# A change to a kernel

A Trainium2 kernel in raw Bass. Each change is traced through the code before it is run; then its result is given, and at the end why.

## The inputs

The reference program's inputs, by name, type and shape:

~~~text
L0_attn_x: float32 [2, 1024, 256]
L0_attn_W_K: float32 [16, 128, 256]
L0_attn_W_Q: float32 [16, 128, 256]
L0_attn_W_V: float32 [16, 128, 256]
L0_attn_W_O: float32 [256, 2048]
L0_ffn_router_weight: float32 [32, 256]
L0_ffn_e_score_correction_bias: float32 [32]
L0_ffn_gate_proj: float32 [32, 128, 256]
L0_ffn_up_proj: float32 [32, 128, 256]
L0_ffn_down_proj: float32 [32, 256, 128]
L0_ffn_shared_gate: float32 [256, 256]
L0_ffn_shared_up: float32 [256, 256]
L0_ffn_shared_down: float32 [256, 256]
~~~

## The kernel

This version passes the check below. Parts that the changes do not touch are left out, as marked.

~~~python
import concourse.bass as bass
import numpy as np
from concourse import mybir
from contextlib import ExitStack
F32 = mybir.dt.float32
F32R = mybir.dt.float32r
BF16 = mybir.dt.bfloat16
ALU = mybir.AluOpType
ACT = mybir.ActivationFunctionType
AX = mybir.AxisListType
P = 128
B, S, D = 2, 1024, 256
H, DH = 16, 128
E, I, SI = 32, 128, 256
G, TOPG, TOPK = 8, 4, 8
# ... lines 16 to 19 left out
ND = D // P
NT = S // P
NQ = 512
NC = S // NQ
# ... lines 24 to 29 stand in the diff
V1.7 X5 T2.2 R2.0 W1.0 R2.1 W1.1 V2.0 V2.1 V2.2 T2.3 X6 V2.3 R2.2 R2.3 W2.0 W2.1 X7 T3.0 T3.1
R3.0 R3.1 X8 V3.0 T3.2 V3.1 T3.3 X9 T3.4 V3.2 T3.5 V3.3 T3.6 V3.4 T3.7 R3.2 V3.5 V3.6 V3.7 X10
R3.3 W3.0 W3.1 X11
"""
START = """
# ... lines 35 to 59 left out
PROJ = [(1, "q", 0), (1, "k", 0), (1, "q", 1), (1, "k", 1),
        (0, "q", 0), (0, "k", 0), (0, "q", 1), (0, "k", 1)] + [(None, "v", n) for n in range(NT // 2)]
NX = len(PROJ)
X_OWN = 4
# ... lines 64 to 68 left out
TILES = 96
PT = TILES // 2
WORD = 16
BIG = 16384.0
RING, WC = 8, 6 * D
WH = WC // 2
GU = 2 * ND * I
PRE = 4
NS = B * NT
# ... lines 78 to 85 stand in the diff
            return what, b, g
        g -= n
def is_rows(g):
    return NT <= g < NT + B * PT
def step_items(n):
    result = [("A", n + 2, 0)] * (n + 2 < NTASK) + [("C", n, 0)]
    return result + [("E", n + 4, 0)] * is_rows(n + 4) + [("B", n + 1, 0)] * (n + 1 < NTASK)
def after_attention():
# ... lines 94 to 100 stand in the diff
        for at in (1, 3) if n < 12 else (2,):
            if extra:
                step.insert(at, extra.pop(0))
        result += step
# ... lines 105 to 119 stand in the diff
        result.insert((n + 1) * len(order) // (len(extra) + 1), item)
    return result
# ... lines 122 to 128 stand in the diff
    count = {"TW": 0, "V": 0, "XYLMQJZ": 0}
    for kind, k, n in order:
        group = next((g for g in count if kind in g), None)
        yield kind, k, n, count.get(group)
        if group:
            count[group] += 1
def count_of(order, what):
    return next(m for *item, m in walk(order) if tuple(item) == what)
# ... lines 137 to 139 left out
    return sum(kind in "XYLMQJZ" for kind, _, _ in order)
def runs():
    result, x_before = [], uses(START)
    for first, end, order in [(0, PAIRS - 1, PAIR), (PAIRS - 1, PAIRS, MIDDLE), (PAIRS, PAIRS + 1, ROUTE),
                              (PAIRS + 1, PAIRS + 2, SLOTS), (PAIRS + 2, PAIRS + 3, DISPATCH),
                              (PAIRS + 3, NP - 1, PAIR),
                              (NP - 1, NP, LAST)]:
# ... lines 147 to 152 left out
    for first, end, order, x_before in RUNS:
# ... lines 154 to 162 left out
def gathered(i):
    return i % NT, i // NT
# ... lines 165 to 170 left out
        build(nc, ctx, x, w_a, w_b, w_o, router, bias, experts, out)
def build(nc, ctx, x, w_a, w_b, w_o, router, bias, experts, out):
    def sb(name, shape, dt=F32, until=ctx):
        return until.enter_context(nc.sbuf_tensor(name, shape, dt))
# ... lines 175 to 181 stand in the diff
    xT_lo = sb("xT_lo", [P, ND, B * S], F32R)
# ... lines 183 to 189 stand in the diff
    raw_a, a_hi, a_lo = sb("raw_a", [P, 1024]), sb("a_hi", [P, 1024], F32R), sb("a_lo", [P, 1024], F32R)
    raw_b, b_hi, b_lo = sb("raw_b", [P, 512]), sb("b_hi", [P, 512], F32R), sb("b_lo", [P, 512], F32R)
    raw_o = sb("raw_o", [P, 2, D])
    o_hi = [sb(f"o_hi{a}", [P, D], F32R) for a in range(2)]
    o_lo = [sb(f"o_lo{a}", [P, D], F32R) for a in range(2)]
# ... lines 195 to 197 left out
    row_sum, inv_sum = sb("row_sum", [P, NC, BC]), sb("inv_sum", [P, NC, BC])
    rw, bias_bc = sb("router_w", [P, ND, E]), sb("bias_bc", [P, E])
    rw_hi, rw_lo = sb("router_hi", [P, ND, E], F32R), sb("router_lo", [P, ND, E], F32R)
    earlier = sb("earlier", [P, G, G])
# ... lines 202 to 218 stand in the diff
    bits = sb("bits", [1, TILES // WORD])
    ends = [sb(f"ends{b}", [1, E], mybir.dt.int32) for b in range(B)]
    expT_b1, counts_b1 = raw_a[0:E, :], raw_b[:, 0:(NT + 1) * E]
    worst_by, worst = raw_b[0:NT * TOPK, 288:288 + P], raw_b[0:NT * TOPK, 416:417]
    worst_row, worst_of = raw_b[0:1, 424:424 + NT * TOPK], raw_b[0:1, 488:488 + TOPK]
    with ExitStack() as attention:
# ... lines 225 to 234 left out
        k_hi = [sb(f"k_hi{a}", [P, S], F32R, attention) for a in range(2)]
        k_lo = [sb(f"k_lo{a}", [P, S], F32R, attention) for a in range(2)]
    with ExitStack() as routing:
        room_b0 = [sb(f"room{n}", [P, S], F32, routing) for n in range(3)]
        counts_b0 = sb("counts", [P, (NT + 1) * E], F32, routing)
        expT_b0 = sb("expT", [E, S], F32, routing)
    ring_cols = sb("ring", [P, RING * WC], F32R)
    ring = [ring_cols[:, n * WC:(n + 1) * WC] for n in range(RING)]
# ... lines 243 to 251 stand in the diff
    yq = [sb(f"yq{n}", [P, 4 * D])[:, :] for n in range(YQ)]
    rooms = [[r[:, :] for r in room_b0], [r[:, :] for r in room_b1]]
    rank_parts = [[rooms[b][1][:, n * NQ:(n + 1) * NQ].rearrange("p (t g h) -> p t g h", g=G, h=G)
                   for n in range(2)] for b in range(B)]
    expT, counts = [expT_b0[:, :], expT_b1], [counts_b0[:, :], counts_b1]
    thr_int = slots[0][:, 0, 0:NT]
    ps_s = [ctx.enter_context(nc.psum_tensor(f"ps_s{n}", [P, S], F32)) for n in range(2)]
# ... lines 259 to 261 left out
    ps_gu = [ps_s[n][:, 0:NQ] for n in range(2)]
# ... lines 263 to 265 left out
    s_const, s_load = sem("const"), [sem(f"load{n}") for n in range(B * NT // 2)]
    s_in, s_router = sem("in"), sem("router")
    s_raw_a, s_raw_b = sem("raw_a"), sem("raw_b")
    s_raw_o = [sem(f"raw_o{a}") for a in range(2)]
    s_stats, s_pow, s_apply = sem("stats"), sem("pow"), sem("apply")
    s_a, s_b, s_v1 = sem("split_a"), sem("split_b"), sem("split_v1")
    s_o = [sem(f"split_o{a}") for a in range(2)]
    s_pool = sem("pool_hi")
    s_scores, s_max, s_exp = sem("scores"), sem("max"), sem("exp")
    s_bank, s_hi, s_bank_free = sem("bank"), sem("pT_hi"), sem("bank_free")
    s_pv = sem("pv")
    s_x, s_x_hi, s_x_free = sem("x"), sem("x_hi"), sem("x_free")
    s_z_hi, s_z_lo = sem("z_hi"), sem("z_lo")
    s_inv = sem("inv_sum")
    s_route, s_seen, s_slots, s_tables = sem("route"), sem("seen"), sem("slots"), sem("tables")
    s_zeroed, s_xs = sem("zeroed"), [[sem("xs0")], [sem(f"xs1_{n}") for n in range(FLYING)]]
    s_raw, s_pre = [sem(f"raw{n}") for n in range(2)], sem("pre_split")
    s_ws = [sem(f"ws{n}") for n in range(2)]
    s_ring, s_w = [sem(f"ring{n}") for n in range(RING)], sem("weights")
    s_xq, s_xT, s_xs_hi, s_xs_lo = [sem(f"xq{n}") for n in range(2)], sem("xT"), sem("xs_hi"), sem("xs_lo")
    s_gu, s_silu, s_h = sem("gu"), sem("silu"), sem("h")
# ... lines 287 to 293 stand in the diff
    WS0 = 16
    CONSTS = 25 + WORD
    X_SCORES = [X0 + x_before + count_of(order, ("M", b, 0)) + 1
                for b, (order, x_before) in enumerate([(ROUTE, X_ROUTE), (LAST, X_LAST)])]
# ... lines 298 to 300 left out
    X_TOKENS = X0 + X_LAST + count_of(LAST, ("Y", 2 * NC - 1, ND - 1)) + 1
# ... lines 302 to 305 left out
    def _(sp):
# ... lines 307 to 311 left out
        sp.dma_start(rw[:, :, :], router).then_inc(s_in, 16)
        sp.dma_start(bias_bc[:, :], bias.partition_broadcast(P)).then_inc(s_in, 16)
        for n in range(2):
            sp.dma_start(raw[n][:, :], experts[n]).then_inc(s_raw[n], 16)
            sp.sem_inc(s_ws[n], WS0)
        sp.wait_ge(s_const, CONSTS)
        def store_split(e, p, k, last):
            sp.wait_ge(s_pre, p * PRE + k + 1)
            sp.dma_start(ws[e], split_to[k % 2][:, :].bitcast(F32)).then_inc(s_ws[k % 2], 16)
            if not last:
                sp.dma_start(raw[k % 2][:, :], experts[e + 2]).then_inc(s_raw[k % 2], 16)
        def pair(p, now, then, count):
            sp.wait_ge(s_a, 2 * (p + 1))
            if then is not None:
                sp.dma_start(raw_a[:, :], w_a[then]).then_inc(s_raw_a, 16)
            if count:
                store_split(p * PRE, p, 0, False)
            sp.wait_ge(s_o[1], p + O0)
            sp.dma_start(raw_o[:, 1, :], w_o[now * 2 + 1]).then_inc(s_raw_o[1], 16)
            for k in range(1, 3) if count else ():
                store_split(p * PRE + k, p, k, False)
            sp.wait_ge(s_b, p + 1)
            if then is not None:
                sp.dma_start(raw_b[:, :], w_b[then]).then_inc(s_raw_b, 16)
            sp.wait_ge(s_o[0], p + 1)
            if then is not None:
                sp.dma_start(raw_o[:, 0, :], w_o[then * 2]).then_inc(s_raw_o[0], 16)
            for k in range(3, count):
                store_split(p * PRE + k, p, k, count > PRE and k >= count - 2)
# ... lines 341 to 347 stand in the diff
        pair(PAIRS - 1, PAIRS - 1, 0, PRE + 2)
        with sp.Fori(0, PAIRS - 1) as i:
            pair(PAIRS + i, i, i + 1, 0)
        pair(NP - 1, PAIRS - 1, None, 0)
        def relay(idx):
            sp.wait_ge(s_ring[idx % RING], 16 * (idx // RING) + 16)
            sp.sem_inc(s_w, 1)
        def again(place):
            slot = (1 - place) % RING
            loads = sum(idx % RING == slot for idx in range(2 + E))
            sp.wait_ge(s_ring[slot], 16 * (loads + place // RING))
            sp.sem_inc(s_w, 1)
        def load(slot, which):
            sp.dma_start(ring[slot].bitcast(F32), ws[which]).then_inc(s_ring[slot], 16)
        def until_done(b, e):
            until = sp.value_load(ends[b][0:1, e:e + 1], min_val=0, max_val=TILES)
            sp.wait_ge(s_y, until + y_done(b, 0))
        for idx in range(2 + E):
            if idx == 0:
                sp.wait_ge(s_tables, 1)
            elif idx == 3:
                sp.wait_ge(s_pv, PV0 + NP * TRS)
            elif RING <= idx < RING + 2:
                sp.wait_ge(s_y, y_done(0, 0))
# ... lines 372 to 377 left out
        for place in range(RING, E):
            if place == RING:
                sp.wait_ge(s_tables, 2)
# ... lines 381 to 384 left out
        for n in range(2):
            until_done(1, E - 1 - (E + n - RING))
            load((1 - E - n) % RING, E + n)
            again(E + n - 1)
# ... lines 389 to 396 stand in the diff
            sp.wait_ge(s_out[b], 16 * NT // 2)
        for n in range(YQ):
            sp.wait_ge(s_ys[n], 16 * B * PT // 2 // YQ)
    @block.gpsimd
    def _(pool):
        pool.memset(ident[:, :], 0.0).then_inc(s_const, 1)
        pool.memset(neg_half[:, :], -0.5).then_inc(s_const, 1)
        pool.memset(zero[:, :], 0.0).then_inc(s_const, 1)
        pool.memset(ident_bf[:, :], 0.0).then_inc(s_const, 1)
        pool.memset(causal[:, :], 0.0).then_inc(s_const, 1)
        pool.wait_ge(s_const, 5)
        for m in (ident, ident_bf):
            pool.affine_select(out=m[:, :], in_=m[:, :], compare_op=ALU.not_equal, fill=1.0,
                               base=0, pattern=[[-1, P]], channel_multiplier=1).then_inc(s_const, 1)
        pool.affine_select(out=causal[:, :], in_=causal[:, :], compare_op=ALU.is_ge, fill=MASKED,
                           base=0, pattern=[[-1, P]], channel_multiplier=1).then_inc(s_const, 1)
        pool.sem_inc(s_o[1], O0)
        def split(hi, lo, src, count, done):
            pool.tensor_tensor(hi, src, zero[:, 0:1].to_broadcast([P, src.shape[-1]]),
                               ALU.add).then_inc(s_pool, 1)
            pool.wait_ge(s_pool, count + 1)
            pool.tensor_tensor(lo, src, hi.bitcast(F32), ALU.subtract).then_inc(done, 1)
        def power(q):
            pool.wait_ge(s_stats, (q + 1) * STATS)
            pool.tensor_tensor(inv[:, q % 2, :], var[:, q % 2, :],
                               neg_half[:, 0:1].to_broadcast([P, BC]), ALU.pow).then_inc(s_pow, 1)
        def split_a(count):
            for part in range(2):
                at = slice(part * 512, (part + 1) * 512)
# ... lines 426 to 428 left out
        pool.wait_ge(s_apply, APPLY - BC)
# ... lines 430 to 433 left out
        pool.wait_ge(s_raw_o[0], 16)
        split(o_hi[0][:, :], o_lo[0][:, :], raw_o[:, 0, :], 3, s_o[0])
        pool.wait_ge(s_in, 32)
# ... lines 437 to 443 stand in the diff
        pool.memset(below[:, :, :], 1.0).then_inc(s_const, 1)
        pool.memset(earlier[:, :, :], 1.0).then_inc(s_const, 1)
        pool.memset(gain[:, :], 0.0).then_inc(s_const, 1)
        for i in range(WORD):
            pool.memset(bit[:, :].rearrange("p (w i) -> p w i", i=WORD)[:, :, i],
                        float(2 ** (4 + i)) if i else 0.0).then_inc(s_const, 1)
        pool.iota(number_int, pattern=[[1, TILES]], base=0, channel_multiplier=0).then_inc(s_const, 1)
        pool.iota(thr_int, pattern=[[P, NT]], base=0, channel_multiplier=0).then_inc(s_const, 1)
        pool.wait_ge(s_const, 18 + 1 + WORD)
        pool.tensor_copy(number[:, :], number_int).then_inc(s_const, 1)
        pool.tensor_copy(thr[:, 1:], thr_int[:, 1:]).then_inc(s_const, 1)
        pool.memset(thr[:, 0:1], -1.0).then_inc(s_const, 1)
        pool.affine_select(out=tri[:, :], in_=tri[:, :], compare_op=ALU.is_gt, fill=0.0,
                           base=0, pattern=[[1, P]], channel_multiplier=-1).then_inc(s_const, 1)
        pool.affine_select(out=below[:, :, :], in_=below[:, :, :], compare_op=ALU.is_gt, fill=0.0,
                           base=0, pattern=[[1, E], [-1, E]], channel_multiplier=0).then_inc(s_const, 1)
        pool.affine_select(out=earlier[:, :, :], in_=earlier[:, :, :], compare_op=ALU.is_gt, fill=0.0,
                           base=0, pattern=[[1, G], [-1, G]], channel_multiplier=0).then_inc(s_const, 1)
# ... lines 462 to 482 left out
        def pair(b, p, order, x_before):
# ... lines 484 to 509 left out
            if dispatching:
                if p == PAIRS + 3:
                    pool.wait_ge(s_slots, 1)
                    pool.wait_ge(s_zeroed, 16 * (B + 1) * PAIRS)
                paced_scatters(p, range(1, 4), 0)
            pool.wait_ge(s_raw_b, 16 * p + 32)
            pool.wait_ge(s_x, x_before + count_of(order, ("X", X_OWN - 1, 0)) + 1)
# ... lines 517 to 527 left out
                    pre_split(p, k, n)
                    n += 1
        each_pair(pool, pair, PAIRS + 3)
        power(6)
# ... lines 532 to 541 stand in the diff
                pool.wait_ge(s_xs[1][i % FLYING], 16 * (i // FLYING))
# ... lines 543 to 553 stand in the diff
                pool.wait_ge(s_ys[n], (((quad + (YQ - n)) >> 2) + PT // 2 // YQ) * 16)
# ... lines 555 to 561 stand in the diff
        pe.sem_inc(s_pv, PV0)
        pe.wait_ge(s_const, 8)
        def three(to, w_hi, w_lo, m_hi, m_lo, start, stop):
            pe.matmul(to, w_hi, m_hi, start=start, stop=False)
            pe.matmul(to, w_hi, m_lo, start=False, stop=False)
            return pe.matmul(to, w_lo, m_hi, start=False, stop=stop)
        def transpose_xn(q, d, bank):
            for t in range(BC):
                pe.wait_ge(s_apply, (q + 1) * APPLY - BC + t + 1)
                last = pe.transpose(bank[:, t * P:(t + 1) * P],
                                    xn[:, q % NC * BC + t, d * P:(d + 1) * P], ident[:, :])
            last.then_inc(s_x, 1)
        def project(b, n, bank, weights):
            a, what, part = PROJ[n]
# ... lines 576 to 581 left out
            if what == "v":
                for j in range(2):
                    t = b * S + (2 * part + j) * P
                    for d in range(ND):
                        m = slice(512 + d * 2 * DH, 512 + (d + 1) * 2 * DH)
                        last = three(bank[:, j * 2 * DH:(j + 1) * 2 * DH],
                                     xT_hi[:, d, t:t + P], xT_lo[:, d, t:t + P],
                                     w_hi[:, m], w_lo[:, m], d == 0, d == ND - 1)
            else:
                at = 0 if what == "q" else ND * DH
                t = b * S + part * NQ
                for d in range(ND):
                    w = slice(at + d * DH, at + (d + 1) * DH)
                    last = three(bank[:, :], w_hi[:, w], w_lo[:, w], xT_hi[:, d, t:t + NQ],
                                 xT_lo[:, d, t:t + NQ], d == 0, d == ND - 1)
            last.then_inc(s_x, 1)
        def scores(a, r, row, x_need):
# ... lines 599 to 601 left out
            to = ps_s[r % 2]
            for k0 in range(0, width(r), NQ):
                k1 = max(min(width(r), k0 + NQ), k0 + 2 * P)
                diagonal = k0 <= r * P < k1
                last = three(to[:, k0:k1], q_hi[a][:, q], q_lo[a][:, q], k_hi[a][:, k0:k1],
                             k_lo[a][:, k0:k1], True, not diagonal)
                if diagonal:
                    last = pe.matmul(to[:, r * P:(r + 1) * P], ident_bf[:, :], causal[:, :],
                                     start=False, stop=True)
            last.then_inc(s_scores, 1)
        def transpose(c, n, bank, use, rows):
            pe.wait_ge(s_bank_free, use + BANK0 - 1)
            pe.wait_ge(s_exp, rows + EXP0)
            for j in range(max(n - c * BC, 0), BC):
                last = pe.transpose(bank[:, j * P:(j + 1) * P], prob[c][:, j, n * P:(n + 1) * P],
# ... lines 617 to 628 left out
        def project_out(a, n, bank, use, chunk, weights):
# ... lines 630 to 632 left out
            for j in range(2):
                q = slice((2 * n + j) * P, (2 * n + j + 1) * P)
                last = three(bank[:, j * D:(j + 1) * D], z_hi[:, q], z_lo[:, q],
# ... lines 636 to 654 left out
        def logits(b, c, to):
            at = slice(b * S + c * NQ, b * S + (c + 1) * NQ)
            for d in range(ND):
                last = three(to[0:E, :], rw_hi[:, d, :], rw_lo[:, d, :], xT_hi[:, d, at],
                             xT_lo[:, d, at], d == 0, d == ND - 1)
            last.then_inc(s_x, 1)
        def transpose_scores(to, b):
            for t in range(NT):
                last = pe.transpose(to[:, t * E:(t + 1) * E], expT[b][:, t * P:(t + 1) * P],
# ... lines 664 to 684 left out
        def gate_up(g):
            what, b, i = task(g)
# ... lines 687 to 690 left out
            if what == "s":
# ... lines 692 to 696 left out
                at = slice(b * S + i * P, b * S + (i + 1) * P)
                rows = [[(xT_hi[:, d, at], xT_lo[:, d, at]) for d in range(ND)]] * 2
            else:
# ... lines 700 to 702 left out
                at = [(e + 2 if b == 0 else e * (RING - 1) + E + 1) & (RING - 1) for e in (first, second)]
# ... lines 704 to 707 left out
                rows = [[(xs_hi[g % 2][:, c], xs_lo[g % 2][:, c]) for c in cut] for cut in cuts]
            for j in range(2):
                hi, lo = [weights[g][j][:, at:at + GU].rearrange("p (m d i) -> p d m i", m=2, d=ND)
                          for at in (0, WH)]
                to = ps_gu[g % 2][:, j * 2 * I:(j + 1) * 2 * I].rearrange("p (m i) -> p m i", m=2)
                for d in range(ND):
                    last = three(to, *rows[j][d], hi[:, d], lo[:, d], d == 0, d == ND - 1)
            last.then_inc(s_gu, 1)
        def transpose_rows(g):
            _, b, i = task(g)
# ... lines 718 to 721 left out
            for j in range(2):
                for d in range(ND):
                    at = (j * ND + d) * P
                    last = pe.transpose(ps_xT[u % 2][:, at:at + P],
                                        xq[u // 2 % 2][:, u % 2 * 2 + j, d * P:(d + 1) * P], ident[:, :])
            last.then_inc(s_xT, 1)
        def transpose_h(g):
# ... lines 729 to 733 left out
            for j in range(2):
                last = pe.transpose(ps_hT[:, j * I:(j + 1) * I], h[g % 2][:, j * I:(j + 1) * I], ident[:, :])
            last.then_inc(s_hT, 1)
        def y_free(g):
            if g < 2:
                return
            what, b, i = task(g - 2)
# ... lines 741 to 744 left out
        def down(g):
            what, _, _ = task(g)
# ... lines 747 to 752 left out
            for j in range(2):
                at = slice(j * I, (j + 1) * I)
                w = weights[g][j]
                hi, lo = w[:, GU:WH], w[:, WH + GU:]
                to = ps_y[g % 2][:, 0:D] if what == "s" else ps_y[g % 2][:, j * D:(j + 1) * D]
                last = three(to, hT_hi[g % 2][:, at], hT_lo[g % 2][:, at], hi, lo,
# ... lines 759 to 764 left out
        def moe(kind, g):
            if kind == "A":
                gate_up(g)
            elif kind == "B":
                transpose_h(g)
            elif kind == "C":
                down(g)
            elif kind == "E":
                transpose_rows(g)
        for kind, k, n, m in walk(START):
# ... lines 775 to 779 left out
            elif kind == "X":
                half = 1 if PROJ[k][1] != "v" and PROJ[k][2] == 1 or k >= X_OWN + 6 else 0
# ... lines 782 to 814 left out
        for kind, g, _ in tail_items():
            moe(kind, g)
    @block.scalar
    def _(act):
# ... lines 819 to 826 left out
        def project(n, bank, use):
            a, what, part = PROJ[n]
# ... lines 829 to 846 left out
        def attend(kind, k, n, m, p):
# ... lines 848 to 852 left out
            elif kind == "T":
# ... lines 854 to 857 left out
                to = pL_hi[:, P:] if j == BC - 1 else pT_hi[t % 3][:, j * P:]
# ... lines 859 to 874 left out
        def moe(kind, g):
            what, b, i = task(g)
            u = g - NT
            if kind == "A":
                act.wait_ge(s_gu, g + 1)
                act.activation(sg[g % 2].rearrange("p (j i) -> p j i", j=2),
                               ps_gu[g % 2].rearrange("p (j m i) -> p j m i", j=2, m=2)[:, :, 0],
                               ACT.Silu).then_inc(s_silu, 1)
                if g == 0:
                    for q in range(2):
                        load_rows(q)
            elif kind == "B":
                act.wait_ge(s_hT, g + 1)
                if g >= 2:
                    act.wait_ge(s_y, 2 * g - 2)
                act.activation(hT_hi[g % 2], ps_hT, ACT.Copy).then_inc(s_hT_hi, 1)
                if 2 <= u <= B * PT and u % 2 == 0:
                    store_rows(u // 2 - 1)
            elif kind == "C" and what == "m":
                act.wait_ge(s_y, 2 * g + 2)
                q = u // 2
                if q >= YQ and u % 2 == 0:
                    act.wait_ge(s_ys[q % YQ], 16 * (q // YQ))
                act.activation(yq[q % YQ][:, u % 2 * NQ:(u % 2 + 1) * NQ], ps_y[g % 2],
                               ACT.Copy).then_inc(s_y_out, 1)
            elif kind == "E":
                act.wait_ge(s_xT, u + 1)
# ... lines 902 to 907 stand in the diff
            if kind == "Y":
                xn_high(k, n, bank, m)
            elif kind == "X":
                project(k, bank, m)
            elif kind == "R":
                exponentials(n, n)
        def pair(_, p, order, x_before):
            for kind, k, n, m in walk(order):
# ... lines 916 to 923 left out
                elif kind == "M":
                    act.wait_ge(s_x, x_before + m + 1)
                    act.activation(flat(score), ps_x[:, 0:NT * E], ACT.Copy).then_inc(s_x_hi, 1)
# ... lines 927 to 929 left out
                elif kind == "J":
                    act.wait_ge(s_x, x_before + m + 1)
                    act.activation(worst_by, ps_x[0:NT * TOPK, 0:P], ACT.Copy).then_inc(s_x_hi, 1)
                elif kind == "Z":
                    act.wait_ge(s_x, x_before + m + 1)
                    act.activation(worst_row, ps_x[0:1, 0:NT * TOPK], ACT.Copy).then_inc(s_x_hi, 1)
                elif kind in "ABCE":
                    moe(kind, k)
                elif kind in "RTVW":
# ... lines 939 to 946 stand in the diff
        dve.sem_inc(s_x_free, X0)
        def norm(q, stage):
            k, tile = q % 2, q % (B * NC) * BC
            if stage < 2 and q < B * NC:
                dve.wait_ge(s_load[2 * q + stage], 16)
            if stage < 2:
                own = q * STATS
                for t in range(2 * stage, 2 * stage + 2):
                    dve.bn_stats(stats[:, k, t, :], acc[:, tile + t, :]).then_inc(s_stats, 1)
                if stage == 1:
                    dve.wait_ge(s_stats, own + BC)
                    for t in range(BC):
                        dve.bn_aggr(mv[:, k, t, :], stats[:, k, t, :]).then_inc(s_stats, 1)
                    dve.wait_ge(s_stats, own + 2 * BC)
                    dve.tensor_scalar(var[:, k, :], mv[:, k, :, 1], EPS, None,
                                      ALU.add).then_inc(s_stats, 1)
                return
            if stage == 2:
                own = q * APPLY
                dve.wait_ge(s_pow, q + 1)
                dve.tensor_tensor(tmp[:, k, :], inv[:, k, :], inv[:, k, :],
                                  ALU.mult).then_inc(s_apply, 1)
                dve.wait_ge(s_apply, own + 1)
                dve.tensor_tensor(tmp2[:, k, :], tmp[:, k, :], var[:, k, :],
                                  ALU.mult).then_inc(s_apply, 1)
                dve.wait_ge(s_apply, own + 2)
                dve.tensor_scalar(tmp[:, k, :], tmp2[:, k, :], -0.5, 1.5, ALU.mult, ALU.add)\
                    .then_inc(s_apply, 1)
                dve.wait_ge(s_apply, own + 3)
                dve.tensor_tensor(scale[:, k, :], inv[:, k, :], tmp[:, k, :],
# ... lines 977 to 983 stand in the diff
            dve.wait_ge(s_x_hi, use + 1)
            dve.tensor_tensor(xT_lo[:, d, at], bank[:, :], xT_hi[:, d, at].bitcast(F32),
                              ALU.subtract).then_inc(s_x_free, 1)
        def project(n, bank, use):
            a, what, part = PROJ[n]
            dve.wait_ge(s_x_hi, use + 1)
            if what == "v":
                src = bank[:, :].rearrange("p (t a h) -> p a t h", t=2, a=2)
                t = slice(2 * part, 2 * part + 2)
                dve.tensor_tensor(v_lo[0][:, t, :], src[:, 0], v_hi[0][:, t, :].bitcast(F32),
                                  ALU.subtract).then_inc(s_x_free, 1)
            elif what == "q":
                at = slice(part * NQ, (part + 1) * NQ)
                dve.scalar_tensor_tensor(q_lo[a][:, at], bank[:, :], DH ** -0.5,
                                         q_hi[a][:, at].bitcast(F32), ALU.mult,
                                         ALU.subtract).then_inc(s_x_free, 1)
            else:
                at = slice(part * NQ, (part + 1) * NQ)
                dve.tensor_tensor(k_lo[a][:, at], bank[:, :], k_hi[a][:, at].bitcast(F32),
                                  ALU.subtract).then_inc(s_x_free, 1)
        def maximum(r, row):
            dve.wait_ge(s_scores, row + 1)
            dve.tensor_reduce(neg_max[:, r:r + 1], ps_s[r % 2][:, 0:width(r)], AX.X, ALU.max,
                              negate=True).then_inc(s_max, 1)
        def attend(kind, k, n, m, b, p):
# ... lines 1009 to 1027 left out
            elif kind == "W":
                dve.wait_ge(s_bank, p * BANKED + m + 1)
                dve.wait_ge(s_inv, p * 4 + k + 1)
                for j in range(2):
                    q = 2 * n + j
                    to = acc[:, b * NT + c * BC + q, :]
                    last = dve.scalar_tensor_tensor(
# ... lines 1035 to 1038 left out
        def step(*instructions):
            nonlocal routed
            for instruction in instructions:
                instruction.then_inc(s_route, 1)
            routed += len(instructions)
        def ready():
            dve.wait_ge(s_route, routed)
        m4 = biased[:, :, :].rearrange("p t (g k) -> p t g k", k=E // G)
        def route(b, stage):
# ... lines 1048 to 1096 left out
            elif stage == 8:
                step(dve.tensor_scalar(chosen[:, :, :], taken[:, :, :], NEVER, None, ALU.is_equal))
                ready()
                step(dve.tensor_tensor(taken[:, :, :], chosen[:, :, :], score[:, :, :], ALU.mult))
                ready()
                step(dve.reduce_sum(total[:, :], taken[:, :, :], AX.X))
            elif stage == 9:
                step(dve.tensor_scalar(total[:, :], total[:, :], 1e-20, None, ALU.add))
                ready()
                step(dve.reciprocal(inv_total[:, :], total[:, :]))
# ... lines 1107 to 1113 stand in the diff
            room = rooms[b]
            rank_of = counts[b][:, 0:NT * E].rearrange("p (t e) -> p t e", e=E)
            key = room[2][:, 0:NT * E].rearrange("p (t e) -> p t e", e=E)
            wide = [r.rearrange("p (a e) -> p a e", e=E) for r in room]
            if stage == 0:
                for t in range(NT):
                    ready()
                    add = dve.tensor_tensor(seen[:, t + 1, :], seen[:, t, :], chosen[:, t, :], ALU.add)
                    if t < NT - 1:
                        step(add)
                add.then_inc(s_seen, 1)
# ... lines 1125 to 1135 left out
            elif stage == 4:
                step(dve.scalar_tensor_tensor(key, base[:, :].unsqueeze(1).to_broadcast([P, NT, E]),
                                              float(P), rank_of, ALU.mult, ALU.add))
                step(dve.tensor_copy(ends[b][:, :], end[0:1, :]))
            elif stage == 5:
                step(dve.tensor_scalar(key, key, -1.0, BIG, ALU.mult, ALU.add))
                ready()
                step(dve.tensor_tensor(key, key, chosen[:, :, :], ALU.mult))
            elif stage == 6:
                step(*[dve.max(best[:, t, :], key[:, t, :]) for t in range(NT)])
# ... lines 1146 to 1186 stand in the diff
                dve.wait_ge(*written[b, t])
            written[b, t] = signal, count
        def moe(kind, g):
            what, b, i = task(g)
            u = g - NT
            if kind == "A":
                dve.wait_ge(s_silu, g + 1)
# ... lines 1194 to 1202 stand in the diff
                                  ALU.subtract).then_inc(s_hT_lo, 1)
            elif kind == "C" and what == "s":
                if g == 0:
                    dve.wait_ge(s_bank_free, BANK0 + NP * BANKED)
                dve.wait_ge(s_y, 2 * g + 2)
                last_write(b, i, s_y_add, b * NT + i + 1)
                to = acc[:, b * NT + i, :]
                dve.tensor_tensor(to, ps_y[g % 2][:, 0:D], to, ALU.add).then_inc(s_y_add, 1)
            elif kind == "E":
# ... lines 1212 to 1225 stand in the diff
                norm(k, n)
            elif kind == "Y":
                xn_low(k, n, bank, m)
            elif kind == "X":
# ... lines 1230 to 1233 left out
        dve.wait_ge(s_const, CONSTS)
        def pair(b, p, order, x_before):
            for kind, k, n, m in walk(order):
                if kind == "N":
# ... lines 1238 to 1240 left out
                    if n == 2 and order is LAST and k == NC:
                        dve.wait_ge(s_xs[0][0], 16 * NT * TOPK)
# ... lines 1243 to 1247 left out
                elif kind == "L":
                    dve.wait_ge(s_x_hi, x_before + m + 1)
                    part = expT[k][:, n * NQ:(n + 1) * NQ]
# ... lines 1251 to 1264 left out
                elif kind == "J":
                    dve.wait_ge(s_x_hi, x_before + m + 1)
                    dve.tensor_reduce(worst, worst_by, AX.X, ALU.min).then_inc(s_x_free, 1)
                elif kind == "Z":
                    dve.wait_ge(s_x_hi, x_before + m + 1)
                    step(dve.tensor_reduce(worst_of, worst_row.rearrange("p (t k) -> p k t", k=TOPK),
                                           AX.X, ALU.min))
                    ready()
                    dve.tensor_scalar(need[:, :], worst_of, -1.0, BIG,
                                      ALU.mult, ALU.add).then_inc(s_x_free, 1)
                elif kind in "ABCE":
                    moe(kind, k)
# ... lines 1277 to 1287 stand in the diff
    def by_chunk(w):
        w = np.swapaxes(w, -1, -2)
        w = w.reshape(*w.shape[:-2], ND, P, w.shape[-1])
        return np.swapaxes(w, -3, -2)
    a = {k: np.asarray(v) for k, v in inputs.items()}
    wq, wk, wv = (by_chunk(a["L0_attn_W_" + n]) for n in "QKV")
    first = [w[0::2].reshape(PAIRS, P, ND * DH) for w in (wq, wk)]
# ... lines 1295 to 1300 left out
    up = by_chunk(np.concatenate([a["L0_ffn_up_proj"], shared(a["L0_ffn_shared_up"])]))
    down = np.concatenate([a["L0_ffn_down_proj"].transpose(0, 2, 1),
                           shared(a["L0_ffn_shared_down"].T)])
    arrays = {
# ... lines 1305 to 1310 left out
        "experts": np.concatenate([gate.reshape(EX, P, ND * I), up.reshape(EX, P, ND * I), down],
                                  axis=2),
# ... lines 1313 to 1321 left out
~~~

## The check

Each version is built for the chip and then run in the instruction-level simulator with its race detector on. The run must end, and the outputs must be finite and agree with the reference within bounds. A version can fail by a data race, a semaphore race, a deadlock, NaN or inf, wrong values, a read of memory that it has not written, or a refusal by the build. The simulator fills memory that was never written with NaN and refuses most reads of bytes that still belong to an earlier tile.

## Change 1, to the kernel above

~~~diff
--- before.py
+++ after.py
@@ -24,6 +24,7 @@
 BC = NQ // P
 PAIRS = H // 2
 EX = E + SI // I
+DX = D + E
 PAIR = """
 T0.0 T0.1 R0.0 X0 T0.2 V0.0 T0.3 V0.1 R0.1 X1 V0.2 V0.3 R0.2 R0.3 W0.0 W0.1 X2 T1.0 T1.1 R1.0
 R1.1 X3 T1.2 V1.0 T1.3 R1.2 V1.1 T1.4 V1.2 V1.3 T1.5 R1.3 V1.4 T1.6 T1.7 X4 V1.5 T2.0 V1.6 T2.1
@@ -78,8 +79,7 @@
 NTASK = NS + B * PT
 TASKS = [("s", 0, NT), ("m", 0, PT), ("m", 1, PT), ("s", 1, NT)]
 TAIL = 36
-COMBINE = NT + PT + 6
-YQ, GATHERS, FLYING = 4, 32, 4
+YQ, FLYING = 4, 4
 def task(g):
     for what, b, n in TASKS:
         if g < n:
@@ -94,7 +94,7 @@
     extra = items("N3.0 Y2.1 N3.1 N3.2 N3.3 Y3.0 Y3.1 L1.0 L1.1 M1")
     extra += [("G", 1, n) for n in range(10)] + [("K", 1, 0), ("Q", 1, 0)]
     extra += [("K", 1, n) for n in range(1, 7)] + [("J", 1, 0), ("Z", 1, 0)]
-    extra += [("K", 1, n) for n in range(7, 19)]
+    extra += [("K", 1, n) for n in range(7, 13)]
     result = [extra.pop(0), ("B", 0, 0)]
     for n in range(TAIL):
         step = step_items(n)
@@ -105,15 +105,7 @@
     assert not extra
     return result
 def tail_items():
-    result, late = [], [("F", 1, i) for i in range(NT * TOPK)]
-    for n in range(TAIL, NTASK):
-        result += step_items(n)
-        if n >= COMBINE and 2 * (n - COMBINE) < NT * TOPK:
-            result += [("F", 0, 2 * (n - COMBINE)), ("F", 0, 2 * (n - COMBINE) + 1)]
-        if n >= NT + B * PT:
-            result += late[:8]
-            del late[:8]
-    return result + late
+    return [item for n in range(TAIL, NTASK) for item in step_items(n)]
 def woven(order, extra):
     result = list(order)
     for n, item in reversed(list(enumerate(extra))):
@@ -122,7 +114,7 @@
 START, PAIR, MIDDLE = items(START), items(PAIR), items(MIDDLE)
 ROUTE, LAST = items(ROUTE), items(LAST) + after_attention()
 SLOTS = woven(PAIR, [("G", 0, n) for n in range(10)] + [("K", 0, 0), ("Q", 0, 0)])
-DISPATCH = woven(PAIR, [("K", 0, n) for n in range(1, 19)])
+DISPATCH = woven(PAIR, [("K", 0, n) for n in range(1, 13)])
 def flat(t):
     return t[:, :, :].rearrange("p a b -> p (a b)")
 def walk(order):
@@ -175,7 +167,7 @@
     def sem(name):
         return ctx.enter_context(nc.semaphore("s_" + name))
     ws = nc.dram_tensor("ws", [EX, P, WC], F32, kind="Internal").ap()
-    xs = [nc.dram_tensor(f"xs_{b}", [TILES * P, D], F32, kind="Internal").ap() for b in range(B)]
+    xs = [nc.dram_tensor(f"xs_{b}", [TILES * P, DX], F32, kind="Internal").ap() for b in range(B)]
     ys = [nc.dram_tensor(f"ys_{b}", [TILES * P, D], F32, kind="Internal").ap() for b in range(B)]
     acc = sb("acc", [P, B * NT, D])
     xT_hi = sb("xT_hi", [P, ND, B * S], F32R)
@@ -183,7 +175,7 @@
     ident, ident_bf = sb("ident", [P, P]), sb("ident_bf", [P, P], BF16)
     causal = sb("causal", [P, P], BF16)
     zero, neg_half = sb("zero", [P, 1]), sb("neg_half", [P, 1])
-    xn = sb("xn", [P, NT, D])
+    xn = sb("xn", [P, NT, DX])
     stats, mv = sb("stats", [P, 2, BC, 6]), sb("mv", [P, 2, BC, 2])
     var, inv = sb("var", [P, 2, BC]), sb("inv", [P, 2, BC])
     tmp, tmp2, scale = sb("tmp", [P, 2, BC]), sb("tmp2", [P, 2, BC]), sb("scale", [P, 2, BC])
@@ -202,17 +194,17 @@
     score, biased = sb("score", [P, NT, E]), sb("biased", [P, NT, E])
     pair_a, pair_b, group = sb("pair_a", [P, NT, G]), sb("pair_b", [P, NT, G]), sb("group", [P, NT, G])
     rank, kept = sb("rank", [P, NT, G]), sb("kept", [P, NT, G])
-    best, taken = sb("best", [P, NT, 8]), sb("taken", [P, NT, E])
+    best, blank = sb("best", [P, NT, 8]), sb("blank", [P, DX])
+    taken = blank[:, 0:NT * E].rearrange("p (t e) -> p t e", e=E)
     total, inv_total = sb("total", [P, NT]), sb("inv_total", [P, NT])
-    coeff = sb("coeff", [P, NT, E])
+    coeff = xn[:, :, D:]
     below, thr = sb("below", [P, E, E], BF16), sb("thr", [P, NT])
     tri, ones = sb("tri", [P, P], BF16), sb("ones", [P, P], BF16)
     chosen, seen = sb("chosen", [P, NT, E], BF16), sb("seen", [P, NT + 1, E], BF16)
     slots = [sb(f"slots{b}", [P, NT, TOPK], mybir.dt.int32) for b in range(B)]
-    ck = [sb(f"ck{b}", [P, NT, TOPK]) for b in range(B)]
     tiles, base, end = sb("tiles", [P, E]), sb("base", [P, E]), sb("end", [P, E])
-    number_int = sb("number_int", [1, TILES], mybir.dt.int32)[:, :]
-    number, owner = sb("number", [1, TILES]), sb("owner", [1, TILES])
+    number_int = sb("number_int", [P, TILES], mybir.dt.int32)[:, :]
+    number, owner = sb("number", [P, TILES]), [sb(f"owner{b}", [P, TILES]) for b in range(B)]
     need = sb("need", [1, TOPK], mybir.dt.int32)
     owners = [sb(f"owners{b}", [1, TILES // WORD], mybir.dt.int32) for b in range(B)]
     bit, gain = sb("bit", [1, TILES]), sb("gain", [1, TILES])
@@ -243,9 +235,9 @@
     later = sb("later", [P, 10 * D])
     with ExitStack() as routing:
         room_b1 = [sb(f"late_room{n}", [P, S], F32, routing) for n in range(3)]
-    yg = [sb(f"yg{n}", [P, D])[:, :] for n in range(GATHERS // 2)]
-    yg += [t[:, d, n * D:(n + 1) * D].bitcast(F32) for t in (xT_hi, xT_lo) for d in range(ND) for n in range(S // D)]
-    xq = [sb(f"xq{n}", [P, 4, D])[:, :, :] for n in range(2)]
+    moe_sum = sb("moe_sum", [P, 12, D])
+    picked, factor = sb("picked", [P, 4, E]), sb("factor", [P, 4, 4])
+    xq = [sb(f"xq{n}", [P, 4, DX])[:, :, :] for n in range(2)]
     xs_hi, xs_lo = [[t[:, n * NQ:(n + 1) * NQ] for n in range(2)] for t in (a_hi, a_lo)]
     sg, h = [[sb(f"{w}{n}", [P, 2 * I])[:, :] for n in range(2)] for w in ("sg", "h")]
     hT_hi, hT_lo = [[sb(f"hT_{w}{n}", [P, 2 * I], F32R)[:, :] for n in range(2)] for w in ("hi", "lo")]
@@ -287,7 +279,7 @@
     s_hT, s_hT_hi, s_hT_lo = sem("hT"), sem("hT_hi"), sem("hT_lo")
     s_y, s_y_out, s_y_add = sem("y"), sem("y_out"), sem("y_add")
     s_ys = [sem(f"ys{n}") for n in range(YQ)]
-    s_yg, s_acc = [sem(f"yg{n}") for n in range(GATHERS)], sem("acc")
+    s_yg, s_acc, s_factor = [sem(f"yg{t}") for t in range(NT)], sem("acc"), sem("factor")
     s_need = sem("need")
     s_out = [sem(f"out{b}") for b in range(B)]
     EXP0, BANK0, PV0, X0, O0 = 2, 2, 3, 1, 1
@@ -341,7 +333,8 @@
             if count:
                 for rows in (*xs, ys[1]):
                     to = rows.rearrange("(i t p) d -> i p t d", i=PAIRS, p=P)[now]
-                    sp.dma_start(to, flat(taken).unsqueeze(1).to_broadcast([P, TILES // PAIRS, D]))\
+                    row = rows.shape[-1]
+                    sp.dma_start(to, blank[:, 0:row].unsqueeze(1).to_broadcast([P, TILES // PAIRS, row]))\
                         .then_inc(s_zeroed, 16)
         with sp.Fori(0, PAIRS - 1) as i:
             pair(i, i, i + 1, PRE)
@@ -389,8 +382,11 @@
         again(E + 1)
         for n in range(B * NT // 2):
             b, t = divmod(2 * n, NT)
-            done = NT * TOPK - NT + t + 2
-            sp.wait_ge(s_acc, b * NT * TOPK + done)
+            if b == 0:
+                for of in (t, t + 1):
+                    sp.wait_ge(s_yg[of], 16 * TOPK)
+            else:
+                sp.wait_ge(s_acc, t + 2)
             sp.dma_start(out[b, t * P:(t + 2) * P, :].rearrange("(t p) d -> p t d", p=P),
                          acc[:, 2 * n:2 * n + 2, :]).then_inc(s_out[b], 16)
         for b in range(B):
@@ -437,7 +433,7 @@
         split(flat(rw_hi), flat(rw_lo), flat(rw), 4, s_router)
         pool.memset(pL_hi[:, 0:P].bitcast(F32), 0.0).then_inc(s_const, 1)
         pool.memset(pL_lo[:, 0:P].bitcast(F32), 0.0).then_inc(s_const, 1)
-        pool.memset(flat(taken), 0.0).then_inc(s_const, 1)
+        pool.memset(blank[:, :], 0.0).then_inc(s_const, 1)
         pool.memset(ones[:, :], 1.0).then_inc(s_const, 1)
         pool.memset(seen[:, 0, :], 0.0).then_inc(s_const, 1)
         pool.memset(tri[:, :], 1.0).then_inc(s_const, 1)
@@ -532,10 +528,13 @@
         power(7)
         def gather(b, i):
             t, k = gathered(i)
-            n = (b * NT * TOPK + i) % GATHERS
+            to = acc[:, t, :] if b == 0 else moe_sum[:, t, :]
+            n = b * NT * TOPK + i - FLYING
+            if n >= 0:
+                pool.wait_ge(s_yg[n % NT], 16 * (n // NT) + 16)
             pool.indirect_dma_start(
-                yg[n], None, ys[b],
-                bass.IndirectOffsetOnAxis(ap=slots[b][:, t, k:k + 1], axis=0)).then_inc(s_yg[n], 16)
+                to, None, ys[b], bass.IndirectOffsetOnAxis(ap=slots[b][:, t, k:k + 1], axis=0),
+                compute_op=ALU.bypass if (b, k) == (1, 0) else ALU.add).then_inc(s_yg[t], 16)
         pool.wait_ge(s_slots, 2)
         for i in range(NT * TOPK):
             if i >= FLYING:
@@ -543,11 +542,11 @@
             scatter(1, i)
         for n in range(YQ):
             pool.wait_ge(s_ys[n], 16 * PT // 2 // YQ)
+        pool.wait_ge(s_y_add, NT)
         for i in range(NT * TOPK):
-            if i >= GATHERS:
-                pool.wait_ge(s_acc, i - GATHERS + 1)
             gather(0, i)
         pool.wait_ge(s_x_free, X_NEED)
+        pool.wait_ge(s_tables, 2)
         for k in range(TOPK):
             quad = pool.value_load(need[0:1, k:k + 1], min_val=0, max_val=TILES * P - 1) >> 9
             for n in range(YQ):
@@ -555,7 +554,6 @@
             pool.sem_inc(s_need, 1)
             for t in range(NT):
                 i = k * NT + t
-                pool.wait_ge(s_acc, NT * TOPK + i - GATHERS + 1)
                 gather(1, i)
     @block.tensor
     def _(pe):
@@ -902,6 +900,7 @@
                 act.wait_ge(s_gu, g - 1)
                 act.activation(xs_hi[g % 2], ps_xT[u % 2], ACT.Copy).then_inc(s_xs_hi, 1)
                 if u % 2 and u // 2 + 2 < B * PT // 2:
+                    act.wait_ge(s_factor, 3 * (u // 2) + 3)
                     load_rows(u // 2 + 2)
         for kind, k, n, m in walk(START):
             bank = [ps_x, ps_z][(m or 0) % 2]
@@ -939,8 +938,7 @@
                     attend(kind, k, n, m, p)
         each_pair(act, pair)
         for kind, g, _ in tail_items():
-            if kind != "F":
-                moe(kind, g)
+            moe(kind, g)
     @block.vector
     def _(dve):
         dve.sem_inc(s_bank_free, BANK0)
@@ -977,7 +975,7 @@
                                   ALU.mult).then_inc(s_apply, 1)
                 dve.wait_ge(s_apply, own + 4)
             for t in range(2 * stage - 4, 2 * stage - 2):
-                dve.tensor_scalar(xn[:, q % NC * BC + t, :], acc[:, tile + t, :], mv[:, k, t, 0:1],
+                dve.tensor_scalar(xn[:, q % NC * BC + t, 0:D], acc[:, tile + t, :], mv[:, k, t, 0:1],
                                   scale[:, k, t:t + 1], ALU.subtract, ALU.mult).then_inc(s_apply, 1)
         def xn_low(half, d, bank, use):
             at = slice(half * NQ, (half + 1) * NQ)
@@ -1107,7 +1105,7 @@
                 ready()
                 step(dve.tensor_scalar(inv_total[:, :], inv_total[:, :], SCALE, None, ALU.mult))
                 ready()
-                step(dve.tensor_tensor(coeff[:, :, :], taken[:, :, :],
+                step(dve.tensor_tensor(coeff, taken[:, :, :],
                                        inv_total[:, :].unsqueeze(2).to_broadcast([P, NT, E]), ALU.mult))
         def dispatch(b, stage):
             ready()
@@ -1146,41 +1144,31 @@
                 ready()
                 dve.tensor_scalar(slots[b][:, :, :], best[:, :, :], -1.0, BIG,
                                   ALU.mult, ALU.add).then_inc(s_slots, 1)
-            elif stage < 13:
-                half = (stage - 7) // 3
-                t = slice(half * NT // 2, (half + 1) * NT // 2)
-                shape = [P, NT // 2, TOPK, E]
-                same, part = [r.rearrange("p (t k e) -> p t k e", k=TOPK, e=E) for r in room[0:2]]
-                if stage % 3 == 1:
-                    step(dve.tensor_tensor(same, key[:, t, :].unsqueeze(2).to_broadcast(shape),
-                                           best[:, t, :].unsqueeze(3).to_broadcast(shape), ALU.is_equal))
-                elif stage % 3 == 2:
-                    step(dve.tensor_tensor(part, same, coeff[:, t, :].unsqueeze(2).to_broadcast(shape),
-                                           ALU.mult))
+            else:
+                third = (stage - 7) // 2
+                j = slice(third * E, (third + 1) * E)
+                done = room[third % 2].rearrange("p (j e) -> p j e", e=E)
+                if stage % 2:
+                    step(dve.tensor_tensor(done, end[:, :].unsqueeze(1).to_broadcast([P, E, E]),
+                                           number[:, j].unsqueeze(2).to_broadcast([P, E, E]), ALU.is_le))
                 else:
-                    step(dve.reduce_sum(ck[b][:, t, :], part, AX.X))
-            else:
-                third = (stage - 13) // 2
-                j = slice(third * E, (third + 1) * E)
-                done = room[third % 2][0:1, :].rearrange("p (j e) -> p j e", e=E)
-                if stage % 2:
-                    step(dve.tensor_tensor(done, end[0:1, :].unsqueeze(1).to_broadcast([1, E, E]),
-                                           number[0:1, j].unsqueeze(2).to_broadcast([1, E, E]), ALU.is_le))
-                else:
-                    step(dve.reduce_sum(owner[0:1, j], done, AX.X))
-                if stage == 18:
+                    step(dve.reduce_sum(owner[b][:, j], done, AX.X))
+                if stage == 12:
                     ready()
-                    step(dve.tensor_scalar(owner[:, :], owner[:, :], E - 1.0, None, ALU.min))
+                    step(dve.tensor_scalar(owner[b][:, :], owner[b][:, :], E - 1.0, None, ALU.min))
                     ready()
-                    step(dve.tensor_tensor(gain[:, 1:], owner[:, 1:], owner[:, 0:TILES - 1], ALU.subtract))
+                    step(dve.tensor_tensor(gain[:, 1:], owner[b][0:1, 1:], owner[b][0:1, 0:TILES - 1], ALU.subtract))
                     ready()
                     step(dve.tensor_tensor(gain[:, 1:], gain[:, 1:], bit[:, 1:], ALU.mult))
                     ready()
                     step(dve.reduce_sum(bits[:, :], gain[:, :].rearrange("p (w i) -> p w i", i=WORD), AX.X))
                     ready()
-                    dve.tensor_tensor(owners[b][:, :], bits[:, :],
-                                      owner[:, :].rearrange("p (w i) -> p w i", i=WORD)[:, :, 0],
-                                      ALU.add).then_inc(s_tables, 1)
+                    step(dve.tensor_tensor(owners[b][:, :], bits[:, :],
+                                           owner[b][0:1, :].rearrange("p (w i) -> p w i", i=WORD)[:, :, 0],
+                                           ALU.add))
+                    ready()
+                    dve.tensor_scalar(owner[b][:, :], owner[b][:, :], -1.0 if b else 1.0, b * (E - 1.0),
+                                      ALU.mult, ALU.add).then_inc(s_tables, 1)
         written = {}
         def last_write(b, t, signal, count):
             if (b, t) in written:
@@ -1194,9 +1182,17 @@
                 if g >= 2:
                     dve.wait_ge(s_hT, g - 1)
                 by = [t.rearrange("p (j i) -> p j i", j=2) for t in (h[g % 2], sg[g % 2])]
-                dve.tensor_tensor(by[0], by[1],
-                                  ps_gu[g % 2].rearrange("p (j m i) -> p j m i", j=2, m=2)[:, :, 1],
-                                  ALU.mult).then_inc(s_h, 1)
+                up = ps_gu[g % 2].rearrange("p (j m i) -> p j m i", j=2, m=2)[:, :, 1]
+                if what == "s":
+                    dve.tensor_tensor(by[0], by[1], up, ALU.mult).then_inc(s_h, 1)
+                else:
+                    q = u // 2
+                    dve.wait_ge(s_factor, 3 * q + 3)
+                    for j in range(2):
+                        at = u % 2 * 2 + j
+                        last = dve.scalar_tensor_tensor(by[0][:, j], by[1][:, j], factor[:, q % 4, at:at + 1],
+                                                        up[:, j], ALU.mult, ALU.mult)
+                    last.then_inc(s_h, 1)
             elif kind == "B":
                 dve.wait_ge(s_hT_hi, g + 1)
                 dve.tensor_tensor(hT_lo[g % 2], ps_hT, hT_hi[g % 2].bitcast(F32),
@@ -1212,14 +1208,21 @@
                 dve.wait_ge(s_xs_hi, u + 1)
                 dve.tensor_tensor(xs_lo[g % 2], ps_xT[u % 2], xs_hi[g % 2].bitcast(F32),
                                   ALU.subtract).then_inc(s_xs_lo, 1)
-        def combine(b, i):
-            t, k = gathered(i)
-            at = b * NT * TOPK + i
-            dve.wait_ge(s_yg[at % GATHERS], 16 * (at // GATHERS) + 16)
-            last_write(b, t, s_acc, at + 1)
-            to = acc[:, b * NT + t, :]
-            dve.scalar_tensor_tensor(to, yg[at % GATHERS], ck[b][:, t, k:k + 1], to,
-                                     ALU.mult, ALU.add).then_inc(s_acc, 1)
+                if u % 2 == 0:
+                    factors(u // 2)
+        def factors(q):
+            b, i = divmod(q, PT // 2)
+            if i == 0:
+                dve.wait_ge(s_tables, b + 1)
+            dve.tensor_tensor(picked[:, :, :], number[:, 0:E].unsqueeze(1).to_broadcast([P, 4, E]),
+                              owner[b][:, 4 * i:4 * i + 4].unsqueeze(2).to_broadcast([P, 4, E]),
+                              ALU.is_equal).then_inc(s_factor, 1)
+            dve.wait_ge(s_xq[q % 2], 16 * (q // 2) + 16)
+            dve.wait_ge(s_factor, 3 * q + 1)
+            dve.tensor_tensor(picked[:, :, :], picked[:, :, :], xq[q % 2][:, :, D:], ALU.mult)\
+                .then_inc(s_factor, 1)
+            dve.wait_ge(s_factor, 3 * q + 2)
+            dve.reduce_sum(factor[:, q % 4, :], picked[:, :, :], AX.X).then_inc(s_factor, 1)
         for kind, k, n, m in walk(START):
             bank = [ps_x, ps_z][(m or 0) % 2]
             if kind == "N":
@@ -1277,11 +1280,13 @@
                 else:
                     attend(kind, k, n, m, b, p)
         each_pair(dve, pair)
-        for kind, k, n in tail_items():
-            if kind == "F":
-                combine(k, n)
-            else:
-                moe(kind, k)
+        for kind, g, _ in tail_items():
+            moe(kind, g)
+        for t in range(NT):
+            dve.wait_ge(s_yg[t], 16 * B * TOPK)
+            last_write(1, t, s_acc, t + 1)
+            to = acc[:, NT + t, :]
+            dve.tensor_tensor(to, moe_sum[:, t, :], to, ALU.add).then_inc(s_acc, 1)
 def kernel(**inputs):
     import concourse.bacc as bacc
     from concourse.bass_utils import run_bass_kernel_spmd
~~~

### Trace

1. The diff, in order.
 - `DX = D + E` = 288. `COMBINE`, `GATHERS` and the F items go. K stages end at 12, not 18.
 - `xs` rows and `xn` grow to 288 columns. The zeroing DMA reads `blank[:, 0:row]`.
 - `taken` becomes a view of `blank`, `coeff` a view of `xn`. `ck` goes. `number` and `owner` span P partitions, one `owner` per batch.
 - `moe_sum` [P,12,256], `picked` and `factor` replace `yg`. `xq` is [P,4,288].
 - `s_yg` has 8 entries, and `s_factor` is new.
 - SP's output waits change. Pool gathers accumulate into `acc` or `moe_sum`.
 - ACT waits on `s_factor` before `load_rows`.
 - DVE: dispatch stages 7 to 12, the scaled product in A, `factors` in E, a final add into `acc`.

2. Space. Before the attention area, per partition: `xn` +1024, `blank` +128, `coeff` -1024, `ck` -512, the second `owner` +384: net 0. Later, `yg` releases 16384 bytes; `moe_sum` takes 12288, `picked` 512, `factor` 64, `xq` +1024. That shrinks.

3. Overlay. `room_b1` is three tiles of 4096 bytes, 12288, released just before `moe_sum` is allocated. Does `picked`, live while K(1,·) uses those rooms, alias them? `moe_sum` is exactly 12288 bytes, so `picked` starts beyond. `moe_sum` itself is written only after `pool.wait_ge(s_tables, 2)`, which follows stage 12 of batch 1, the last user of the rooms. `xq` moves down 3520 bytes. Its first load follows `act.wait_ge(s_gu, 1)`, which comes after PE's last scores, and it still lies past the rooms.

4. Who writes the coefficient columns? Route stage 9 writes `xn[:, :, D:]`, and norm now writes only `0:D`. For batch 0 the scatters wait on `s_slots` 1, after stage 9. For batch 1, G(1,9) could overwrite columns still being scattered for batch 0; `dve.wait_ge(s_xs[0][0], 16 * NT * TOPK)` stands at N2.2 in LAST, earlier than G(1,9). Padding rows get zeros in all 288 columns from the widened zeroing. The bodies of `scatter` and `load_rows` are left out; they are unchanged, and both sides of each copy grew together.

5. `blank` and `taken`. Pool memsets 288 columns before `CONSTS`, with the number of increments unchanged. The zeroing DMA count stays 3 per pair. The order between zeroing and the route's write of `taken` concerns the same bytes as before; its deciding lines are left out.

6. Dispatch stages. Stage 7 is odd: third 0, compare into room 0; 8 reduces; 9 and 10 use room 1; 11 and 12 use room 0, columns 64:96. `ready()` opens each stage. `end` is declared [P,E], beside the per-partition `base`; its writer is left out, and `base[:, :]` is read on all partitions. Does the in-place change of `owner` harm the tables? `owners[b]` is now a `step`, `ready()` follows, and then the transform increments `s_tables`. So both are complete when `s_tables` rises.

7. Batch 1 reversal. `owner` counts finished places. The ring slot for batch 1 is `(e * 7 + 33) & 7`, that is 1 - place mod 8. Place 0 gives slot 1, and expert 31 was loaded as idx 33 into slot 33 % 8 = 1. So expert = 31 - place, matching `-1.0` and `E - 1.0`. Batch 0 is multiplied by 1 and gets 0.

8. `factors` trips. q=0 runs at E of g=8, step n=4; `s_tables` 1 came in DISPATCH. It waits for `s_xq[0]` 16, then `s_factor` 1 and 2, and leaves 3. A of g=8 runs at n=6 and waits for 3. At q=24, u=48, step n=52: b=1, i=0, `s_tables` 2 was reached inside `after_attention` (36 extras; 1 taken first, 24 by n=11, the remaining 11 by about n=22). Last, q=47: i=23, columns 92:96, inside 96.

9. Can `picked` be overwritten early? In step n=2q+6, A(u=2q) precedes E(u=2q+2) and waits for `3 * q + 3`, so the reduce of q is complete before factors(q+1) writes. `factor[:, q % 4]` is rewritten at n=2q+12, while its last reader, A of u=2q+1, ran at n=2q+7, and DVE's B of the same g, at n=2q+8, waits for `s_hT_hi`, which follows that A's `s_h` through PE and ACT. Closed.

10. `xq` reuse. ACT at odd u waits for `3 * (u // 2) + 3` before loading q+2 into the same buffer. DVE's factors(q) sits in the preceding even E, and needs only loads issued two quads earlier. No cycle forms. PE's reads of the buffer end with `s_xT` u+1, which ACT has already awaited.

11. A's two `scalar_tensor_tensor` calls have one PSUM input and a [P,1] SBUF scalar, all starting at partition 0. Only the second increments `s_h`. The Trainium skill describes the vector queue as strict FIFO with a drain after each operation, so the first half of `h` ends before the counted one.

12. Gathers. Each `gather` n first waits for n-4 on `s_yg[(n-4) % 8]`. At n=8 (t=0,k=1), gather 0 was already awaited at n=4, so two accumulates on one row tile never overlap. The Trainium skill's DMA page warns that an accumulate loses writes landing between its read and write; this wait separates them. The add is issued from GpSimd, where the page allows accumulation. At n=64, gather 60 is awaited at 128 on semaphore 4; semaphore 0 was awaited at 128 at n=60. So SP's `16 * TOPK` = 128 cannot be met by batch 1 increments.

13. Accumulation base. For batch 0, `pool.wait_ge(s_y_add, NT)` covers the eight shared-expert adds, and `s_ys` covers every stored row. For batch 1 `moe_sum` is first written by bypass at k=0; the later seven add. DVE then waits for 256 on each `s_yg[t]`, and `last_write(1, t, ...)` waits for `s_y_add` 9+t before adding to `acc`. SP waits for `s_acc` t+2, final value 8. Removing `s_acc` from Pool leaves nothing unguarded, since `yg` is gone.

14. The values agree: scaling the product by `factor` before the down projection equals scaling its output by `ck`. The riskiest new access is the accumulate into `acc` and `moe_sum`, closed by the `n - FLYING` wait, `s_y_add` and `s_tables` 2. No fault is found in the printed lines; the residue is in the hidden `scatter`, `load_rows` and `end` lines. The forecast is a pass.

Verdict before the run: it passes the check (chance of passing: 80 in 100).

### Result

The version passed the check. It also gave the right result on a Trainium2 chip.

## Why change 1 passed

A near version was refused by the build:

~~~text
AssertionError: ran out of SBUF while allocating tensor k_lo1 (dt.float32r[128, 1024]); need 4096B, have 3904B (base=225440, top=229344)
  line 1321, in kernel: layer(nc, *args, out)
  line 163, in layer: build(nc, ctx, x, w_a, w_b, w_o, router, bias, experts, out)
  line 229, in build: k_lo = [sb(f"k_lo{a}", [P, S], F32R, attention) for a in range(2)]
  line 166, in sb: return until.enter_context(nc.sbuf_tensor(name, shape, dt))
~~~

From that version to this one:

~~~diff
--- before.py
+++ after.py
@@ -203,5 +203,4 @@
     chosen, seen = sb("chosen", [P, NT, E], BF16), sb("seen", [P, NT + 1, E], BF16)
     slots = [sb(f"slots{b}", [P, NT, TOPK], mybir.dt.int32) for b in range(B)]
-    picked, factor = sb("picked", [P, 4, E]), sb("factor", [P, 4, 4])
     tiles, base, end = sb("tiles", [P, E]), sb("base", [P, E]), sb("end", [P, E])
     number_int = sb("number_int", [P, TILES], mybir.dt.int32)[:, :]
@@ -238,4 +237,5 @@
         room_b1 = [sb(f"late_room{n}", [P, S], F32, routing) for n in range(3)]
     moe_sum = sb("moe_sum", [P, 12, D])
+    picked, factor = sb("picked", [P, 4, E]), sb("factor", [P, 4, 4])
     xq = [sb(f"xq{n}", [P, 4, DX])[:, :, :] for n in range(2)]
     xs_hi, xs_lo = [[t[:, n * NQ:(n + 1) * NQ] for n in range(2)] for t in (a_hi, a_lo)]
@@ -1164,7 +1164,10 @@
                     step(dve.reduce_sum(bits[:, :], gain[:, :].rearrange("p (w i) -> p w i", i=WORD), AX.X))
                     ready()
-                    dve.tensor_tensor(owners[b][:, :], bits[:, :],
-                                      owner[b][0:1, :].rearrange("p (w i) -> p w i", i=WORD)[:, :, 0],
-                                      ALU.add).then_inc(s_tables, 1)
+                    step(dve.tensor_tensor(owners[b][:, :], bits[:, :],
+                                           owner[b][0:1, :].rearrange("p (w i) -> p w i", i=WORD)[:, :, 0],
+                                           ALU.add))
+                    ready()
+                    dve.tensor_scalar(owner[b][:, :], owner[b][:, :], -1.0 if b else 1.0, b * (E - 1.0),
+                                      ALU.mult, ALU.add).then_inc(s_tables, 1)
         written = {}
         def last_write(b, t, signal, count):
~~~

The tightest place is SBUF while the attention tensors are live. Before that block the change nets zero bytes per partition: `xn` +1024, `blank` +128, the second `owner` +384, `coeff` -1024, `ck` -512. So that region's load is unchanged, and there is little spare.

The near version declared `picked, factor` beside `slots`, ahead of attention: 4·32·4 + 4·4·4 = 576 bytes. The message gives 229344 - 225440 = 3904 bytes free for `k_lo1`, which needs 4096, so it falls 192 short. Without those 576 bytes, 4480 are free at that point and 384 remain after `k_lo1`. The rule is capacity, stated by the message's allocator.

Placing the line after `moe_sum` puts both tiles where attention has been released, in a region that shrinks by 2496 bytes (16384 out; 12288 + 576 + 1024 in). The order is also safe. `moe_sum` fills exactly the 12288 bytes of `room_b1`, so `picked` lies beyond rooms still in use. The first `factors` call follows `dve.wait_ge(s_xs_hi, u + 1)`, which stands behind PE's and ACT's attention work.

The trace in hindsight. The forecast was right. Step 2 decided the space question: its net of 0 before attention recounts correctly and agrees with the near run, since 3904 + 576 = 4480. Step 3 closes the overlay on `room_b1`. Step 11 leans partly on the drain, which the VectorE page calls no data-visibility fence; strict FIFO is the part that supports it. The left-out lines for `scatter`, `load_rows` and the writer of `end`, named in steps 4, 6 and 14, and the zeroing order in step 5, produced no fault in the check, and the chip run gave the right result. Step 2 formed no total, so it did not show that only 384 bytes were spare.

To carry over. When a change adds small tiles to a kernel with scoped SBUF areas, count the bytes at the tightest scope and check on which side of it each new tile is declared. For a tile laid over a released area, also find the wait that places its first write after the old users.
